# A change to a kernel

A Trainium2 kernel in raw Bass. Each change is traced through the code before it is run; then its result is given, and at the end why.

## The inputs

From the reference program:

~~~python
kernel_name = 'mk_adaln_d2_jaxref_r8_f7acf5'
~~~

The reference program's inputs, by name, type and shape:

~~~text
L0_attn_x: float32 [2, 1024, 256]
L0_attn_Wq: float32 [256, 256]
L0_attn_bq: float32 [256]
L0_attn_Wk: float32 [256, 256]
L0_attn_bk: float32 [256]
L0_attn_Wv: float32 [256, 256]
L0_attn_bv: float32 [256]
L0_ffn_gate_w: float32 [64, 256]
L0_ffn_gu_w: float32 [64, 128, 256]
L0_ffn_dp_w: float32 [64, 256, 64]
L0_ffn_sh_gate_w: float32 [64, 256]
L0_ffn_sh_up_w: float32 [64, 256]
L0_ffn_sh_down_w: float32 [256, 64]
L0_ffn_sh_gate1_w: float32 [1, 256]
L0_c: float32 [2, 256]
L0_wmod: float32 [256, 1536]
L1_attn_W_query: float32 [256, 256]
L1_attn_W_key: float32 [256, 256]
L1_attn_W_value: float32 [256, 256]
L1_attn_W_out: float32 [256, 256]
L1_attn_b_out: float32 [256]
L1_ffn_W_q: float32 [256, 128]
L1_ffn_keys: float32 [2, 64, 64]
L1_ffn_down_embed: float32 [512, 256]
L1_ffn_up_embed: float32 [512, 256]
L1_ffn_gate_w: float32 [256, 1024]
L1_ffn_up_w: float32 [256, 1024]
L1_ffn_down_w: float32 [1024, 256]
L1_c: float32 [2, 256]
L1_wmod: float32 [256, 1536]
~~~

## The kernel

This version passes the check below. Parts that the changes do not touch are left out, as marked.

~~~python
from contextlib import ExitStack
import concourse.bass as bass
from concourse import mybir
F32 = mybir.dt.float32
F32R = mybir.dt.float32r
BF16 = mybir.dt.bfloat16
U32 = mybir.dt.uint32
I32 = mybir.dt.int32
F16 = mybir.dt.float16
ALU = mybir.AluOpType
ACT = mybir.ActivationFunctionType
AX = mybir.AxisListType
P = 128
BATCH, SEQ, D = 2, 1024, 256
T = BATCH * SEQ
NT = T // P
TB = SEQ // P
KC = D // P
GW = 512
NG = T // GW
GB = SEQ // GW
EPS = 1e-5
E0, I0, TOPK = 64, 64, 8
SLOTS = (T * TOPK + E0 * (P - 1)) // P
UNITS0 = (SLOTS + 1) // 2
HEADS, HD = 16, 16
# ... lines 27 to 30 left out
SHIFT_A, SCALE_A, GATE_A, SHIFT_B, SCALE_B, GATE_B = range(6)
HQ = 4
MASKED = -1.0e30
REPLACED = -3.0e38
C_ID, C_MS, C_MT, C_N = 0, 128, 256, 384
# ... lines 36 to 43 left out
        self.sem, self.n = sem, 0
# ... lines 45 to 47 left out
def build(nc, a):
    ctx = ExitStack()
    held = []
    def sem(name):
        held.append(nc.alloc_semaphore(name=name))
        return held[-1]
# ... lines 54 to 59 left out
    with ctx:
# ... lines 61 to 64 left out
        ps = ctx.enter_context(nc.psum_tensor("ps", [P, 8, GW], F32))
        consts = sb(ctx, "consts", [P, C_N])
        cbf = sb(ctx, "cbf", [P, 384], BF16)
        x_tok = sb(ctx, "x_tok", [P, NT, D])
# ... lines 69 to 75 left out
        half = sb(ctx, "minus_half", [P, NT])
# ... lines 77 to 80 left out
        ident = consts[:, C_ID:C_ID + P]
        ident_b = cbf[:, 0:P]
        mask_s = cbf[:, P:2 * P]
# ... lines 84 to 113 left out
        def ln_modulate(layer, shift, scale, g, bank):
            for c in range(KC):
                last = nc.scalar.activation(h_t[:, c, g * GW:(g + 1) * GW], ps[:, bank + c, :], ACT.Identity,
                                            bias=mod_col(layer, shift, c, g // GB),
                                            scale=mod_col(layer, scale, c, g // GB))
            return last
        def high_h(layer, shift, scale, g, bank):
            for c in range(KC):
                last = nc.scalar.activation(h_hi[:, c, g * GW:(g + 1) * GW], ps[:, bank + c, :], ACT.Identity,
                                            bias=mod_col(layer, shift, c, g // GB),
                                            scale=mod_col(layer, scale, c, g // GB))
# ... lines 125 to 162 left out
        def ffn(tag, layer, pairs, w_ap, weighted, raw_in, homes, side=None, prepare=None, kept_out=None,
                ahead=None, tail=None, front=None, s_wst=None, spare=None):
            with ExitStack() as st:
# ... lines 166 to 195 left out
                with nc.Block() as block:
                    @block.sync
                    def _(sp):
                        def load(b, q, slot):
# ... lines 200 to 207 left out
                            if weighted:
                                if fixed and q == 0:
                                    sp.wait_ge(s_wst, 16 * GB * (b + 1))
# ... lines 211 to 215 left out
                                for e in range(2):
                                    row = wt_dram[bass.ds(rows_at[e], 1), b * SEQ:(b + 1) * SEQ]
                                    sp.dma_start(wbc[e * (P // 2):(e + 1) * (P // 2), slot, :],
                                                 row.to_broadcast([P // 2, SEQ])).then_inc(wb_in[slot], 16)
# ... lines 220 to 392 left out
                    def _(dve):
# ... lines 394 to 414 left out
                        def add_back(b):
                            for t in range(TB):
                                dve.wait_ge(s_tr, b * TB + t + 1)
                                nc.vector.tensor_tensor(x_tok[:, b * TB + t, :], ps[:, 4 + t % 4, 0:D],
                                                        x_tok[:, b * TB + t, :], ALU.add).then_inc(s_add, 1)
# ... lines 420 to 500 left out
        late = swap[:, 3 * KC * D:3 * KC * D + 2 * TB * TOPK + D]
        late_weight = late[:, 0:TB * TOPK].rearrange("p (t k) -> p t k", t=TB)
        late_slot = late[:, TB * TOPK:2 * TB * TOPK].bitcast(I32)
        late_gate = late[:, 2 * TB * TOPK:]
        with ExitStack() as st:
# ... lines 506 to 534 left out
            s_proj, s_pev_a, s_pev_d, s_cb = [sem(n) for n in ("a_proj", "a_pev_act", "a_pev_dve", "a_cb")]
# ... lines 536 to 540 left out
            with nc.Block() as block:
# ... lines 542 to 570 left out
                def _(act):
# ... lines 572 to 582 left out
                    for g in range(NG):
                        if g + 1 < NG:
                            modulate(g + 1)
                        for m in range(KC):
                            act.wait_ge(s_proj, 6 * g + m + 1)
# ... lines 588 to 590 left out
                def _(dve):
# ... lines 592 to 614 left out
                    for g in range(NG):
# ... lines 616 to 618 left out
                        for m in range(KC):
                            dve.wait_ge(s_proj, 6 * g + 2 + m + 1)
                            nc.vector.tensor_scalar(kt[:, m, g * GW:(g + 1) * GW], ps[:, 4 + m, :],
                                                    bqk[:, 1, m:m + 1], None, ALU.add).then_inc(s_pev_d, 1)
                        for m in range(2):
                            dve.wait_ge(s_proj, 6 * g + 4 + m + 1)
# ... lines 625 to 637 left out
                def _(pool):
                    nc.gpsimd.memset(half[:, :], -0.5).then_inc(s_half, 1)
# ... lines 640 to 650 left out
                def _(pe):
# ... lines 652 to 665 left out
                    for g in range(NG):
# ... lines 667 to 681 left out
                        for w in range(2):
                            for m in range(KC):
# ... lines 684 to 687 left out
                                last.then_inc(s_proj, 1)
                        for m in range(2):
# ... lines 690 to 700 left out
                            last.then_inc(s_proj, 1)
# ... lines 702 to 707 left out
            s_sc, s_mx, s_exp, s_pt, s_ptd, s_pta, s_av, s_out = [sem(n) for n in
# ... lines 709 to 781 left out
            s_ac, s_w1, s_wmod1, s_mod1, s_modf, s_modr = [sem(f"d_{n}") for n in ("sum", "w1", "wmod1", "mod1", "mod1_out", "mod1_ready")]
# ... lines 783 to 789 left out
            with nc.Block() as block:
# ... lines 791 to 824 left out
                def _(pe):
# ... lines 826 to 865 left out
                    def turned(g):
# ... lines 867 to 1004 left out
                def _(act):
# ... lines 1006 to 1014 left out
                    def exponentials(g):
                        act.wait_ge(s_exi, g + 1)
                        nc.scalar.activation(ex[:, 4 * g:4 * g + 4, :], ex[:, 4 * g:4 * g + 4, :], ACT.Exp)
                        nc.scalar.activation(esg[:, 4 * g:4 * g + 4], lg[:, 4 * g:4 * g + 4, E0], ACT.Exp,
                                             scale=-1.0).then_inc(s_exd, 1)
                    for t in range(NT + 1):
                        if t < NT:
                            n = (t % TB + 1) * P
                            act.wait_ge(s_mx, t + 1)
# ... lines 1024 to 1064 left out
                    def hits(t):
                        act.wait_ge(s_dist, t + 1)
                        nc.scalar.activation(op16[t % 3][:, KP:, :], op16[t % 3][:, KP:, :], ACT.Relu, bias=1.0,
                                             scale=-1.0).then_inc(s_opa, 1)
                    def shared_out(t):
                        act.wait_ge(s_shd_p, t + 1)
                        nc.scalar.activation(xn[:, t, :], ps[:, S_BANK0[t % 4], 0:D], ACT.Copy,
                                             scale=esg[:, t:t + 1]).then_inc(s_she, 1)
# ... lines 1073 to 1109 left out
                def _(dve):
# ... lines 1111 to 1148 left out
                    for t in range(NT + 1):
                        if t < NT:
# ... lines 1151 to 1155 left out
                            nc.vector.tensor_scalar(nmx[:, t:t + 1], mx[:, t:t + 1], -(D ** -0.5), None,
                                                    ALU.mult).then_inc(s_mx, 1)
# ... lines 1158 to 1288 left out
                    def guarded(part):
                        step = mod_link(dve)
                        dve.wait_ge(s_modf, 12 * part + 12)
# ... lines 1292 to 1318 left out
                    dve.wait_ge(s_early, GB)
# ... lines 1320 to 1384 left out
        rzb0 = sb(ctx, "rzb0", [P, KC, SEQ])
        wo = sb(ctx, "wo", [P, KC, D])
        bo = sb(ctx, "bo", [P, KC])
        s_wo = sem("f_wo")
        NU = BATCH * HEADS
        NV = NU // HQ
        KR = 6 * HD
        KM = KR + 3
        STORED = 16 * 2 * HQ
        s_last = [sem("f_last0"), sem("f_last1")]
        cx = raw[:, :, :].rearrange("p q n -> p (q n)")[:, 0:2 * SEQ].rearrange("p (a n) -> p a n", a=2)
        def store_last(engine, half, heads=range(HQ)):
            v, b, cols = NV - 1, BATCH - 1, slice(half * GW, (half + 1) * GW)
            for h in heads:
                u = (v * HQ + h) % HEADS
                at = slice((u % TB) * HD, (u % TB + 1) * HD)
                for dst, r in ((cxt, 32 * h), (zb, 32 * h + HD)):
                    engine.dma_start(dst[at, u // TB, b * SEQ + half * GW:b * SEQ + (half + 1) * GW].bitcast(F32),
                                 cx[r:r + HD, v % 2, cols]).then_inc(s_last[half], 16)
# ... lines 1404 to 1412 left out
        with ExitStack() as vst:
            vs = sb(vst, "v_ones", [P, NU, TB, 2 * HD])
            qk = sb(vst, "qk", [P, 2, 2 * HQ, SEQ], BF16)
            qk_t = h_t[:, :, :].bitcast(BF16).rearrange("p k (s h n) -> p (k s) h n", s=1, h=HQ)
            qs = [qk[:, 0, 0:HQ, :], qk[:, 0, HQ:, :], qk_t[:, 0]]
            ks = [qk[:, 1, 0:HQ, :], qk[:, 1, HQ:, :], qk_t[:, 1]]
# ... lines 1419 to 1422 left out
            causal = sb(vst, "causal", [P, SEQ])
            qk_in = [sem(f"f_qk{i}") for i in range(3)]
            s_sts = [sem(f"e_st{i}") for i in range(4)]
            def load_qk(sp, v):
                slot = v % 3
                rows = qk_dram.rearrange("w n (u d) t -> w n d u t", d=HD)
                for r, n in ((0, 3), (3, 2), (5, 1)):
                    for i in range(n):
                        at = slice(r + i, KR, 6)
                        sp.dma_start(qs[slot][at, :, :],
                                     rows[0, i, :, v * HQ:(v + 1) * HQ, :]).then_inc(qk_in[slot], 16)
                        sp.dma_start(ks[slot][at, :, :],
                                     rows[1, 3 - n, :, v * HQ:(v + 1) * HQ, :]).then_inc(qk_in[slot], 16)
            rest = rzb0[:, :, :].rearrange("p k (r n) -> p (k r) n", n=GW)
# ... lines 1437 to 1446 stand in the diff
                m, w = divmod(j % 4, 2)
                return GB + (j - NJ) // 4, w, m
            def projected(j):
                b, n = divmod(j, 4 * GB)
                m, n = divmod(n, 2 * GB)
                return b * GB + n // 2, n % 2, m
# ... lines 1453 to 1456 left out
            with ExitStack() as st:
                tiles = [(0, j) for j in range(4)] + [(1, j) for j in range(8)]
                NTI = len(tiles)
# ... lines 1460 to 1466 stand in the diff
                entries = []
                for v in range(NV + 1):
# ... lines 1469 to 1477 stand in the diff
                ahead = place[0, HQ * TB] + 1 + EARLY
                counted = [n for n, (v, i) in enumerate(entries) if not isinstance(i, tuple)] + [len(entries)]
                due = [counted[min(len(counted) - 1, ahead + (at * 3 + min(h, 2) + 1) * (HQ * TB + 1) // (3 * NTI)
                                   + min(LEAD, at * LEAD // NTI))] for at in range(NV * NTI) for h in range(HQ)]
                p_pre = xn[:, :, :].rearrange("p (r a) d -> p r (a d)", a=2)
                p_post = rzb0[:, :, :].rearrange("p k (r n) -> p (k r) n", n=GW)
                diagonal = [n for n, (g, j) in enumerate(tiles) if j >= 4 * g]
# ... lines 1485 to 1493 left out
                masked = sb(st, "masked", [P, 2, SEQ])
                s_si, s_mx, s_dch, s_mp, s_rows, s_st, s_exp, s_av, s_cx, s_fill, s_msk = [sem(f"f_{n}") for n in
# ... lines 1496 to 1499 left out
                for n, (v, i) in enumerate(entries):
# ... lines 1501 to 1503 left out
                    s_at.append(first)
                    s_wide = wide
                    taken = range(first, first + (2 if wide else 1))
                    s_free.append(max((s_used[p] for p in taken if s_used[p] is not None), default=None))
                    for p in taken:
# ... lines 1509 to 1526 stand in the diff
                with nc.Block() as block:
                    @block.sync
                    def _(sp):
                        def rows(v):
                            slot = v % 3
                            sp.wait_ge(s_mx, place[v, HQ * TB] + 1)
                            sp.dma_start(qs[slot][KR:KM, :, :].rearrange("p h (i q) -> p (h i) q", q=P),
                                         mrow[:, :]).then_inc(s_rows, 16)
                        def store(v):
                            b = v // (NV // BATCH)
                            sp.wait_ge(s_cx, 2 * (v + 1))
                            for h in range(HQ):
# ... lines 1539 to 1541 left out
                                for dst, r in ((cxt, 32 * h), (zb, 32 * h + HD)):
                                    sp.dma_start(dst[at, k, b * SEQ:(b + 1) * SEQ].bitcast(F32),
                                                 cx[r:r + HD, v % 2, :]).then_inc(s_cst[v % 2], 16)
                        def store_parts(j):
                            g, w, m = projected(j) if j < NJ else late_projected(j)
                            b, col = g // GB, (g % GB) * GW
                            sp.wait_ge(s_p3, j + 1)
                            sp.dma_start(qk_dram[w, :, b * D + m * P:b * D + (m + 1) * P, col:col + GW]
                                         .rearrange("n p c -> p n c"), parts[:, j % 4]).then_inc(s_sts[j % 4], 16)
                        for j in range(NJ):
# ... lines 1552 to 1557 left out
                        sp.wait_ge(s_proj, NJ)
                        rows(0)
                        sp.wait_ge(s_vp, TB // 2)
# ... lines 1561 to 1563 left out
                        for v in range(NV):
                            if v and v + 2 < NV and v + 2 != NV // BATCH:
                                sp.wait_ge(s_st, v * STEPS)
                                load_qk(sp, v + 2)
                            if v + 2 == NV // BATCH:
                                for j in range(NJ, 2 * NJ):
                                    store_parts(j)
                                for i in range(4):
                                    sp.wait_ge(s_sts[i], 16 * NG)
                                sp.wait_ge(s_st, v * STEPS)
# ... lines 1574 to 1581 stand in the diff
                                rows(v + 1)
                        sp.wait_ge(s_cx, 2 * NV - 1)
                        store_last(sp, 0)
                    @block.gpsimd
                    def _(pool):
                        fetched = [0]
                        def fetch(count):
# ... lines 1589 to 1602 stand in the diff
                                                    ALU.subtract).then_inc(s_p3, 1)
                        fetch(5)
                        for j in range(NJ):
                            pool.wait_ge(s_p2, j + 1)
                            if j >= 4:
                                pool.wait_ge(s_sts[j % 4], 16 * (j // 4))
                            nc.gpsimd.tensor_tensor(part3[:, j % 4, :], rest[:, j % 4, :], part2[:, j % 4, :],
                                                    ALU.subtract).then_inc(s_p3, 1)
# ... lines 1611 to 1623 stand in the diff
                                pool.wait_ge(s_exp, (at + 1) * HQ)
                                here = p_tiles(at)[:, :, 0:P]
# ... lines 1626 to 1644 stand in the diff
                    @block.tensor
                    def _(pe):
                        def max_item(v, n):
                            at = place[v, n]
                            bank = row_bank(at)
                            if at == 0:
                                pe.wait_ge(s_h, GB - 1)
                                pe.wait_ge(s_v, NT // BATCH // 2)
                            if s_free[at] is not None:
                                pe.wait_ge(s_mx, s_free[at] + 1)
# ... lines 1655 to 1657 left out
                            if n == HQ * TB:
                                pe.wait_ge(s_mp, v + 1)
                                nc.tensor.transpose(ps[0:3 * HQ * TB, bank, 0:64].bitcast(BF16), mparts[:, :],
                                                    ident_b).then_inc(s_si, 1)
# ... lines 1662 to 1664 left out
                            h, i = divmod(n, TB)
                            k = (i + 1) * P
                            for lo in range(0, k, GW):
                                wd = min(GW, k - lo)
                                out = ps[:, bank + lo // GW, 0:wd]
                                last = nc.tensor.matmul(out, qs[v % 3][0:KR, h, i * P:(i + 1) * P],
                                                        ks[v % 3][0:KR, h, lo:lo + wd], start=True, stop=True)
                            last.then_inc(s_si, 1)
                        def st_tile(v, n, h):
                            g, j = tiles[n]
                            q0 = max(4 * g, j)
                            wd = width(n)
                            s = (v * NTI + n) * HQ + h
                            if n == 0 and h == 0:
# ... lines 1679 to 1688 stand in the diff
                            last = nc.tensor.matmul(out, ks[v % 3][0:KM, h, j * P:(j + 1) * P],
                                                    qs[v % 3][0:KM, h, q0 * P:q0 * P + wd], start=True, stop=True)
                            last.then_inc(s_st, 1)
                        def av_tiles(at):
                            v, n = divmod(at, NTI)
                            g, j = tiles[n]
                            off = (max(4 * g, j) - 4 * g) * P
                            if j == 0 and at:
                                pe.wait_ge(s_cx, 2 * v + g)
# ... lines 1698 to 1705 stand in the diff
                                pe.wait_ge(s_exp, (at + 1) * HQ)
                            for h in range(HQ):
                                last = nc.tensor.matmul(ps[32 * h:32 * h + 32, AV, off:GW], vs[:, v * HQ + h, j, :],
# ... lines 1709 to 1713 left out
                        def product(j, k):
# ... lines 1715 to 1721 left out
                            if k == KC - 1:
                                ins.then_inc(s_proj, 1)
                        def valued(t, banked):
                            if banked:
                                pe.wait_ge(s_rest, banked)
                            for k in range(KC):
                                last = nc.tensor.matmul(v_psum(t), h_t[:, k, t * P:(t + 1) * P],
                                                        wqkv1[:, 2, k, :], start=k == 0, stop=k == KC - 1)
# ... lines 1730 to 1743 stand in the diff
                            else:
                                for t in range(TB + 2 * which, TB + 2 * which + 2):
                                    for k in range(KC):
                                        last = nc.tensor.matmul(ps[:, bank, (t % 2) * D:(t % 2 + 1) * D],
                                                                late_h[:, k, t % 4 * P:(t % 4 + 1) * P],
                                                                wqkv1[:, 2, k, :], start=k == 0, stop=k == KC - 1)
                            last.then_inc(s_si, 1)
                        transposed(1)
                        for j in range(NJ):
                            for k in range(KC):
                                product(j, k)
# ... lines 1755 to 1757 left out
                        for n, e in enumerate(entries[0:ahead]):
                            max_item(*e)
                        for at in range(NV * NTI):
                            v, n = divmod(at, NTI)
                            for h in range(HQ):
                                st_tile(v, n, h)
                                for e in entries[done:due[at * HQ + h]]:
# ... lines 1765 to 1768 left out
                        for at in range(NV * NTI - LAG, NV * NTI):
                            av_tiles(at)
                    @block.scalar
                    def _(act):
                        def context(v, g):
                            act.wait_ge(s_av, v * NTI + (4 if g == 0 else NTI))
# ... lines 1775 to 1780 left out
                        def first(j):
                            act.wait_ge(s_proj, j + 1)
                            if j >= 4:
                                act.wait_ge(s_sts[j % 4], 16 * (j // 4))
                            nc.scalar.copy(part1[:, j % 4, :], ps[:, 2 + j % 4, :]).then_inc(s_p1, 1)
# ... lines 1786 to 1794 stand in the diff
                        def values_out(g):
                            for t in range(4 * g, 4 * g + 4):
                                act.wait_ge(s_vp, 2 * g + (t % 4) // 2 + 1)
                                nc.scalar.copy(v_tile(t), v_bank(t)).then_inc(s_v, 1)
                        modulate(1)
                        split(0)
# ... lines 1801 to 1806 stand in the diff
                            v, n = divmod(at, NTI)
                            w = width(n)
# ... lines 1809 to 1814 left out
                            for h in range(HQ):
                                s = at * HQ + h
# ... lines 1817 to 1822 stand in the diff
                        def maximum(v, n):
                            at = place[v, n]
# ... lines 1825 to 1831 stand in the diff
                                    dve.wait_ge(s_rows, 16 * v)
                                nc.vector.tensor_copy(mrow[:, :], ps[0:3 * HQ * TB, bank, 0:64].bitcast(BF16))\
                                    .then_inc(s_mx, 1)
# ... lines 1835 to 1837 left out
                            if at >= 2:
                                dve.wait_ge(s_mx, at - 1)
                            nc.vector.tensor_tensor_reduce(
                                masked[:, at % 2, 0:k], ps[:, bank:bank + (k + GW - 1) // GW, :]
                                .rearrange("p a n -> p (a n)")[:, 0:k],
                                causal[:, SEQ - k:SEQ], 1.0, REPLACED, ALU.add, ALU.max,
                                accum_out=hmax[:, v % 2, n:n + 1]).then_inc(s_mx, 1)
                        def minus_max(v):
                            m = hmax[:, v % 2, :]
                            part = [mparts[:, n * HQ * TB:(n + 1) * HQ * TB] for n in range(3)]
# ... lines 1848 to 1850 left out
                            dve.wait_ge(s_mx, place[v, HQ * TB - 1] + 1)
                            if v:
                                dve.wait_ge(s_si, place[v - 1, HQ * TB] + 1)
                            link(nc.vector.tensor_scalar(part[0], m, -1.0, None, ALU.mult), 0)
                            link(nc.vector.scalar_tensor_tensor(hrest[:, :], m, -1.0, part[0], ALU.mult, ALU.subtract), 1)
                            link(nc.vector.tensor_copy(part[1], hrest[:, :]), 2)
                            nc.vector.tensor_tensor(part[2], hrest[:, :], part[1], ALU.subtract).then_inc(s_mp, 1)
                        def remainder(j):
                            dve.wait_ge(s_p1, j + 1)
                            if j >= 4:
                                dve.wait_ge(s_p3, j - 3)
# ... lines 1862 to 1879 stand in the diff
                                dve.wait_ge(s_p3, NJ + 4)
                            for t in range(4 * g, 4 * g + 4):
# ... lines 1882 to 1888 stand in the diff
                            if kind == "product":
                                j = which
                                dve.wait_ge(s_sts[j % 4], 16 * (j // 4))
                                nc.vector.tensor_copy(part1[:, j % 4, :], ps[:, bank, :]).then_inc(s_late_p1, 1)
                                dve.wait_ge(s_late_p1, j - NJ + 1)
                                if j >= NJ + 2:
                                    dve.wait_ge(s_p3, j - 1)
                                return nc.vector.tensor_tensor(late_rest[:, j % 2, :], ps[:, bank, :],
                                                               part1[:, j % 4, :], ALU.subtract)
                            for t in range(TB + 2 * which, TB + 2 * which + 2):
# ... lines 1899 to 1916 stand in the diff
                            if n == HQ * TB - 1:
                                minus_max(v)
                        dve.wait_ge(s_st, (NV - 2) * STEPS)
                        for i in range(2):
                            dve.wait_ge(s_cst[i], STORED * (NV // BATCH // 2))
                        link = chain("f_norm", dve)
                        for g in range(GB):
                            normed(g, link)
                        for i in range(2):
                            dve.wait_ge(s_cst[i], STORED * (NV // 2 - 1))
                        for g in range(GB, NG):
                            normed(g, link, (0,))
                        dve.wait_ge(s_cst[0], STORED * (NV // 2))
                        dve.wait_ge(s_last[0], STORED)
                        normed(GB, link, (1,))
        with ExitStack() as keep:
# ... lines 1933 to 1945 left out
            with ExitStack() as mid:
# ... lines 1947 to 1971 left out
                eqs = [sb(mid, "eq", [P, NKEY, TOPK])[:, :, :],
                       wo[:, :, :].rearrange("p k n -> p (k n)").rearrange("p (n j) -> p n j", j=TOPK)]
# ... lines 1974 to 1993 left out
                def front_tensor(pe, u):
                    def projected(g, bank):
                        for m in range(KC):
                            for k in range(KC):
                                last = nc.tensor.matmul(ps[:, bank + m, :], wo[:, k, m * P:(m + 1) * P],
                                                        h_t[:, k, g * GW:(g + 1) * GW], start=k == 0, stop=k == KC - 1)
                        last.then_inc(s_o, 1)
                    def back(g, bank):
                        pe.wait_ge(s_gate, g + 1)
                        for i in range(2):
                            for t in range(2):
                                for c in range(KC):
                                    at = (2 * i + t) * P
                                    last = nc.tensor.transpose(ps[:, bank + i, t * D + c * P:t * D + (c + 1) * P],
                                                               out_t[:, g % 2, c, at:at + P], ident)
                            last.then_inc(s_tr, 1)
                    def turned(g, bank):
# ... lines 2011 to 2069 left out
                def front_scalar(act, u, weights):
                    def gated(g, bank):
# ... lines 2072 to 2074 left out
                        for m in range(KC):
                            last = nc.scalar.activation(out_t[:, g % 2, m, :], ps[:, bank + m, :], ACT.Identity,
                                                        bias=bg[:, m, g // GB:g // GB + 1],
                                                        scale=mod_col(1, GATE_A, m, g // GB))
# ... lines 2079 to 2111 left out
                def front_vector(dve, at):
# ... lines 2113 to 2129 left out
                    if at == 0:
# ... lines 2131 to 2141 left out
                        normed(GB + 1, link, (1,)).then_inc(s_cn, 1)
# ... lines 2143 to 2284 left out
            with ExitStack() as st:
# ... lines 2286 to 2313 left out
                with nc.Block() as block:
                    @block.sync
                    def _(sp):
                        for i in range(NP):
                            b, t = divmod(2 * i, TB)
                            sp.wait_ge(s_add, i + 1)
                            sp.dma_start(a["out"][b, t * P:(t + 2) * P, :].rearrange("(t p) d -> p t d", p=P),
                                         x_tok[:, 2 * i:2 * i + 2, :]).then_inc(s_store, 16)
# ... lines 2322 to 2356 left out
                    def _(dve):
# ... lines 2358 to 2364 left out
                        def masked(j):
# ... lines 2366 to 2391 left out
                        def add(i):
                            dve.wait_ge(s_tr, i + 1)
                            nc.vector.tensor_tensor(x_tok[:, 2 * i:2 * i + 2, :],
                                                    ps[:, back_bank(i), :].rearrange("p (t d) -> p t d", t=2),
                                                    x_tok[:, 2 * i:2 * i + 2, :], ALU.add).then_inc(s_add, 1)
# ... lines 2397 to 2429 left out
                    def _(pe):
# ... lines 2431 to 2487 left out
                        def back(i):
# ... lines 2489 to 2553 left out
    for half in range(2):
# ... lines 2555 to 2583 left out
~~~

## The check

Each version is built for the chip and then run in the instruction-level simulator with its race detector on. The run must end, and the outputs must be finite and agree with the reference within bounds. A version can fail by a data race, a semaphore race, a deadlock, NaN or inf, wrong values, a read of memory that it has not written, or a refusal by the build. The simulator fills memory that was never written with NaN and refuses most reads of bytes that still belong to an earlier tile.

## Change 1, to the kernel above

~~~diff
--- before.py
+++ after.py
@@ -1437,10 +1437,12 @@
             late_h = sb(vst, "late_h", [P, KC, GW])
             late_rows = sb(vst, "late_rows", [P, 4, D])
             late_rest = late_rows[:, :, :].rearrange("p (r a) d -> p r (a d)", a=2)
+            diags = [late_h[:, :, :].rearrange("p k (i n) -> p (k i) n", n=P),
+                     late_rows[:, :, :].rearrange("p t (i n) -> p (t i) n", n=P)]
             s_ln, s_lnt, s_h, s_proj, s_vp, s_p1, s_rest, s_p2, s_p3, s_v, s_ones = [sem(f"e_{n}") for n in
                 ("ln", "lnt", "h", "proj", "vproj", "p1", "rest", "p2", "p3", "v", "ones")]
             s_back = [sem(f"e_back{n}") for n in range(2)]
-            s_sum, s_late_p1, s_late_p2 = [sem(f"e_{n}") for n in ("sum", "late_p1", "late_p2")]
+            s_late_p1, s_late_p2, s_diag, s_summed = [sem(f"e_{n}") for n in ("late_p1", "late_p2", "diagonals", "summed")]
             NJ = 4 * GB
             back = vs[:, HEADS:].rearrange("p u t n -> p (u t n)").rearrange("p (s k d) -> p s k d", s=2, k=TOPK)
             def late_projected(j):
@@ -1460,7 +1462,8 @@
                 STEPS = NTI * HQ
                 LAG = 2
                 EARLY, LATE_ROWS, LEAD = 5, 3, 9
-                LATE_V, FIRST_LATE = NV // BATCH - 1, (2, 14)
+                SUM_AFTER = {(0, 0): 0, (0, 4): 1, (0, 18): 2, (1, 2): 3, (1, 15): 4, (1, 24): 5, (2, 9): 6, (2, 20): 7}
+                LATE_AFTER = {(2, 24 + i): (0, i) for i in range(8)} | {(3, 4 + i): (1, i) for i in range(8)}
                 late_items = [[("turned", GB + g, c) for c in range(KC)]
                               + [("product", j, None) for j in range(NJ + 4 * g, NJ + 4 * g + 4)]
                               + [("value", p, None) for p in range(2 * g, 2 * g + 2)] for g in range(GB)]
@@ -1469,9 +1472,11 @@
                     for n in range(HQ * TB):
                         if v < NV:
                             entries.append((v, n))
-                            if v == LATE_V:
-                                entries.extend((v, late_items[g][n - FIRST_LATE[g]]) for g in range(GB)
-                                               if 0 <= n - FIRST_LATE[g] < len(late_items[g]))
+                            if (v, n) in SUM_AFTER:
+                                entries.append(("late", ("sum", SUM_AFTER[v, n], None)))
+                            if (v, n) in LATE_AFTER:
+                                g, i = LATE_AFTER[v, n]
+                                entries.append(("late", late_items[g][i]))
                         if v and n == (LATE_ROWS if v > 1 else 0):
                             entries.append((v - 1, HQ * TB))
                 place = {e: n for n, e in enumerate(entries)}
@@ -1509,18 +1514,18 @@
                         s_used[p] = n
                 row_bank = lambda at: S_RING[s_at[at]]
                 ST, AV = 2, 5
-                FETCHED = {(0, 0): 2, (0, 1): 2, (0, 2): 2, (0, 3): 6, (0, 8): 2, (0, 9): 2, (0, 10): 2, (0, 11): 2,
-                           (1, 0): 2, (1, 1): 2, (1, 2): 2, (1, 3): 6}
-                LATE_POW = ((0, 3), (1, 10))
-                SUMMED = {(1, 6): 10, (1, 12): 11, (1, 20): 12, (2, 5): 13, (2, 18): 14, (2, 24): 15}
-                LATE_STATS = {(1, 14): GB, (2, 25): GB + 1}
-                LATE_ROWS_AT = {(1, 24): GB, (3, 12): GB + 1}
+                FETCHED = {(0, 0): 4, (0, 1): 3, (0, 2): 3, (0, 3): 8, (0, 8): 2, (0, 9): 2, (0, 10): 2, (0, 11): 4}
+                LATE_POW = ((0, 9), (1, 3))
+                LATE_STATS = {(1, 6): GB, (2, 21): GB + 1}
+                LATE_ROWS_AT = {(2, 22): GB, (3, 2): GB + 1}
+                DIAG_AT = {(0, n): (4 + i // 2, i % 2) for i, n in enumerate((0, 1, 2, 3, 5, 6, 8, 9))}
+                def late_place(kind, which, c=None):
+                    return place["late", (kind, which, c)] + 1
                 PARTED = {}
                 for j in range(NJ, 2 * NJ):
-                    index = place[LATE_V, ("product", j, None)]
+                    index = place["late", ("product", j, None)]
                     at = next(n for n, d in enumerate(due) if d > index) // HQ
-                    PARTED.setdefault(divmod(next(n for n in range(at, NV * NTI) if n % NTI in diagonal), NTI),
-                                      []).append(j)
+                    PARTED.setdefault(divmod(max(n for n in range(at) if n % NTI in diagonal), NTI), []).append(j)
                 def width(n):
                     g, j = tiles[n]
                     return (4 * g + 4 - max(4 * g, j)) * P
@@ -1574,8 +1579,7 @@
                                 load_qk(sp, v + 2)
                             if v:
                                 store(v - 1)
-                            if v == NV // BATCH:
-                                sp.wait_ge(s_sum, TB)
+                            if v == 0:
                                 sp.dma_start(wo[:, :, :], a["wo1"].rearrange("(k p) n -> p k n", p=P)).then_inc(s_wo, 16)
                                 sp.dma_start(bo[:, :], a["bo1"]).then_inc(s_wo, 16)
                             if v + 1 < NV:
@@ -1589,14 +1593,14 @@
                             for n in range(fetched[0], fetched[0] + count):
                                 t, k = divmod(n, TOPK)
                                 if k == 0 and t >= 2:
-                                    pool.wait_ge(s_sum, t - 1)
+                                    pool.wait_ge(s_si, late_place("sum", t - 2))
                                 nc.gpsimd.indirect_dma_start(
                                     back[:, t % 2, k, :], None, y_dram,
                                     bass.IndirectOffsetOnAxis(ap=late_slot[:, n:n + 1].bitcast(U32), axis=0))\
                                     .then_inc(s_back[t % 2], 16)
                             fetched[0] += count
                         def late_parts(j):
-                            pool.wait_ge(s_mx, place[LATE_V, ("product", j, None)] + 1)
+                            pool.wait_ge(s_mx, late_place("product", j))
                             nc.gpsimd.tensor_copy(part2[:, j % 4, :], late_rest[:, j % 2, :]).then_inc(s_late_p2, 1)
                             pool.wait_ge(s_late_p2, j - NJ + 1)
                             nc.gpsimd.tensor_tensor(part3[:, j % 4, :], late_rest[:, j % 2, :], part2[:, j % 4, :],
@@ -1611,13 +1615,7 @@
                             fetch(1)
                         fetch(3)
                         nc.gpsimd.memset(vs[:, 0:HEADS, :, HD:], 1.0).then_inc(s_ones, 1)
-                        pool.wait_ge(s_p3, NJ)
-                        pool.wait_ge(s_ones, 1)
-                        nc.gpsimd.memset(ks[0][KR:KM, :, :], 1.0).then_inc(s_ones, 1)
-                        pool.wait_ge(s_ones, 2)
-                        pool.wait_ge(s_vp, TB // 2)
-                        pool.wait_ge(s_proj, NJ)
-                        fetch(2 * TOPK)
+                        fetch(2 * TOPK + 4)
                         for v in range(NV):
                             for n in diagonal:
                                 at = v * NTI + n
@@ -1626,19 +1624,14 @@
                                 nc.gpsimd.affine_select(here, here, pattern=[[0, HQ], [1, P]], base=0,
                                                         channel_multiplier=-1, compare_op=ALU.is_ge,
                                                         fill=0.0).then_inc(s_msk, 1)
-                                if v == 0 and n in diagonal[2:4]:
-                                    other = 1 + diagonal[2:4].index(n)
-                                    pool.wait_ge(s_msk, diagonal.index(n) + 1)
-                                    nc.gpsimd.memset(ks[other][KR:KM, :, :], 1.0).then_inc(s_fill, 1)
-                                    pool.wait_ge(s_fill, other)
                                 if (v, n) in FETCHED:
                                     fetch(FETCHED[v, n])
                                 if (v, n) == LATE_POW[0]:
                                     ln_pool(pool, 2, (GB,))
                                 if (v, n) == LATE_POW[1]:
                                     ln_pool(pool, 2, (GB + 1,))
-                                if (v, n) == (1, 11):
-                                    pool.wait_ge(s_sum, TB)
+                                if (v, n) == (1, 3):
+                                    pool.wait_ge(s_mx, late_place("sum", TB - 1))
                                     nc.gpsimd.memset(vs[:, HEADS:, :, HD:], 1.0).then_inc(s_ones, 1)
                                 for j in PARTED.get((v, n), ()):
                                     late_parts(j)
@@ -1679,10 +1672,11 @@
                                 pe.wait_ge(s_rows, 16 * (v + 1))
                             if s == 0:
                                 pe.wait_ge(s_rest, NJ)
-                                pe.wait_ge(s_ones, 2)
+                                pe.wait_ge(s_ones, 1)
+                                pe.wait_ge(s_fill, 1)
                                 pe.wait_ge(s_v, TB)
                             if s in (STEPS, 2 * STEPS):
-                                pe.wait_ge(s_fill, s // STEPS)
+                                pe.wait_ge(s_fill, s // STEPS + 1)
                             if s >= 3:
                                 pe.wait_ge(s_exp, s - 2)
                             out = ps[:, ST + s % 3, 0:wd]
@@ -1698,8 +1692,8 @@
                             if at == 0:
                                 pe.wait_ge(s_v, TB)
                             if at == NV // BATCH * NTI:
-                                pe.wait_ge(s_mx, place[LATE_V, ("value", TB // 2 - 1, None)] + 1)
-                                pe.wait_ge(s_ones, 3)
+                                pe.wait_ge(s_mx, late_place("value", TB // 2 - 1))
+                                pe.wait_ge(s_ones, 2)
                             if n in diagonal:
                                 pe.wait_ge(s_msk, v * len(diagonal) + diagonal.index(n) + 1)
                             else:
@@ -1730,14 +1724,20 @@
                             if t % 2:
                                 last.then_inc(s_vp, 1)
                         def late_item(bank, kind, which, c):
-                            if kind == "turned":
+                            if kind == "sum":
+                                pe.wait_ge(s_diag, 2 * which + 2)
+                                pe.wait_ge(s_back[which % 2], 16 * TOPK * (which // 2 + 1))
+                                for k in range(TOPK):
+                                    last = nc.tensor.matmul(ps[:, bank, 0:D], diags[which % 2][:, k, :],
+                                                            back[:, which % 2, k, :], start=k == 0, stop=k == TOPK - 1)
+                            elif kind == "turned":
                                 pe.wait_ge(s_ln, which - GB + 1)
                                 for i in range(4):
                                     last = nc.tensor.transpose(ps[:, bank, i * P:(i + 1) * P],
                                                                late_rows[:, i, c * P:(c + 1) * P], ident)
                             elif kind == "product":
                                 g, w, m = late_projected(which)
-                                pe.wait_ge(s_mx, place[LATE_V, ("turned", g, KC - 1)] + 1)
+                                pe.wait_ge(s_mx, late_place("turned", g, KC - 1))
                                 for k in range(KC):
                                     last = nc.tensor.matmul(ps[:, bank, :], wqkv1[:, w, k, m * P:(m + 1) * P],
                                                             late_h[:, k, :], start=k == 0, stop=k == KC - 1)
@@ -1786,9 +1786,18 @@
                         def second(j):
                             act.wait_ge(s_rest, j + 1)
                             nc.scalar.copy(part2[:, j % 4, :], rest[:, j % 4, :]).then_inc(s_p2, 1)
+                        def diagonals(n, half):
+                            if n >= 2 and half == 0:
+                                act.wait_ge(s_si, late_place("sum", n - 2))
+                            for k in range(4 * half, 4 * half + 4):
+                                last = nc.scalar.activation(diags[n % 2][:, k, :], ident, ACT.Copy,
+                                                            scale=late_weight[:, n, k:k + 1])
+                            last.then_inc(s_diag, 1)
                         def split(g):
                             for j in range(4 * g, 4 * g + 4):
                                 first(j)
+                                if j % 2:
+                                    diagonals(g, j // 2 % 2)
                                 if j % 4:
                                     second(j - 1)
                             second(4 * g + 3)
@@ -1801,6 +1810,9 @@
                         split(1)
                         for g in range(GB):
                             values_out(g)
+                        for n in range(2, 4):
+                            for part in range(2):
+                                diagonals(n, part)
                         nc.scalar.activation(unread[:, :], consts[:, 0:1], ACT.Exp)
                         act.wait_ge(s_p3, NJ)
                         for at in range(NV * NTI):
@@ -1817,6 +1829,8 @@
                                 act.wait_ge(s_st, s + 1)
                                 nc.scalar.activation(p_tile(at, h)[:, 0:w], ps[:, ST + s % 3, 0:w], ACT.Exp,
                                                      scale=HD ** -0.5).then_inc(s_exp, 1)
+                            if (v, n) in DIAG_AT:
+                                diagonals(*DIAG_AT[v, n])
                         context(NV - 1, 1)
                     @block.vector
                     def _(dve):
@@ -1825,7 +1839,7 @@
                             bank = row_bank(at)
                             dve.wait_ge(s_si, at + 1)
                             if isinstance(n, tuple):
-                                late_out(bank, *n).then_inc(s_mx, 1)
+                                late_out(at, bank, *n).then_inc(s_mx, 1)
                                 return
                             if n == HQ * TB:
                                 if v:
@@ -1862,18 +1876,6 @@
                             nc.vector.tensor_tensor(rest[:, j % 4, :], ps[:, 2 + j % 4, :], part1[:, j % 4, :],
                                                     ALU.subtract).then_inc(s_rest, 1)
                         e_link = chain("e_dve", dve)
-                        def summed(t):
-                            n = t - TB
-                            row = wo[:, n % 2, :]
-                            dve.wait_ge(s_back[n % 2], 16 * TOPK * (n // 2 + 1))
-                            e_link(nc.vector.tensor_scalar(row, back[:, n % 2, 0, :], late_weight[:, n, 0:1], None,
-                                                           ALU.mult))
-                            for k in range(1, TOPK):
-                                e_link(nc.vector.scalar_tensor_tensor(row, back[:, n % 2, k, :],
-                                                                      late_weight[:, n, k:k + 1], row,
-                                                                      ALU.mult, ALU.add))
-                            e_link(nc.vector.tensor_tensor(row, row, late_gate, ALU.mult))
-                            nc.vector.tensor_tensor(x_tok[:, t, :], x_tok[:, t, :], row, ALU.add).then_inc(s_sum, 1)
                         def normed_late(g):
                             dve.wait_ge(s_rstd, 2 * NG + g + 1)
                             if g > GB:
@@ -1882,7 +1884,15 @@
                                 last = nc.vector.tensor_scalar(late_rows[:, t % 4, :], x_tok[:, t, :], mv[:, t, 0:1],
                                                                rstd[:, t:t + 1], ALU.subtract, ALU.mult)
                             last.then_inc(s_ln, 1)
-                        def late_out(bank, kind, which, c):
+                        def late_out(at, bank, kind, which, c):
+                            if kind == "sum":
+                                t = TB + which
+                                if at >= 2:
+                                    dve.wait_ge(s_mx, at - 1)
+                                row = masked[:, at % 2, 0:D]
+                                nc.vector.tensor_tensor(row, ps[:, bank, 0:D], late_gate, ALU.mult).then_inc(s_summed, 1)
+                                dve.wait_ge(s_summed, which + 1)
+                                return nc.vector.tensor_tensor(x_tok[:, t, :], x_tok[:, t, :], row, ALU.add)
                             if kind == "turned":
                                 return nc.vector.tensor_scalar(late_h[:, c, :], ps[:, bank, :], mod_col(1, SCALE_A, c, which // GB),
                                                                mod_col(1, SHIFT_A, c, which // GB), ALU.mult, ALU.add)
@@ -1899,18 +1909,19 @@
                                 last = nc.vector.tensor_copy(v_tile(t), ps[:, bank, (t % 2) * D:(t % 2 + 1) * D]
                                                              .rearrange("p (h d) -> p h d", h=HEADS))
                             return last
+                        for n in range(2):
+                            nc.vector.memset(ks[n][KR:KM, :, :], 1.0).then_inc(s_fill, 1)
+                        nc.vector.memset(causal[:, 0:SEQ - P], 0.0)
+                        e_link(nc.vector.tensor_copy(causal[:, SEQ - P:SEQ], mask_s))
                         for j in range(NJ):
                             remainder(j)
-                        nc.vector.memset(causal[:, 0:SEQ - P], 0.0)
-                        e_link(nc.vector.tensor_copy(causal[:, SEQ - P:SEQ], mask_s))
-                        summed(TB)
-                        summed(TB + 1)
                         for v, n in entries:
                             maximum(v, n)
-                            if (v, n) in SUMMED:
-                                summed(SUMMED[v, n])
+                            if (v, n) == (1, 8):
+                                dve.wait_ge(s_vp, TB // 2)
+                                nc.vector.memset(ks[2][KR:KM, :, :], 1.0).then_inc(s_fill, 1)
                             if (v, n) in LATE_STATS:
-                                dve.wait_ge(s_sum, 4 * (LATE_STATS[v, n] - GB) + 4)
+                                dve.wait_ge(s_mx, late_place("sum", 4 * (LATE_STATS[v, n] - GB) + 3))
                                 ln_stats(LATE_STATS[v, n], e_link)
                             if (v, n) in LATE_ROWS_AT:
                                 normed_late(LATE_ROWS_AT[v, n])
~~~

### Trace

**Step 1, the hunks in order.**
- `diags`: eight 128-wide views of `late_h` and of `late_rows`. `s_sum` goes; `s_diag` and `s_summed` arrive.
- `SUM_AFTER`/`LATE_AFTER` put eight "sum" and sixteen late entries into `entries`, keyed `("late", ...)`.
- New `FETCHED`, `LATE_POW`, `LATE_STATS`, `LATE_ROWS_AT`, `DIAG_AT` and `PARTED` (`max` below `at`).
- SP: `wo`/`bo` load at v = 0.
- Pool: `fetch` waits on `s_si`; the `ks` memsets and the waits on `s_p3`, `s_ones`, `s_vp`, `s_proj` go; ones memset at (1, 3).
- PE: the sum is eight matmuls into a ring bank; waits on `s_fill` 1, 2, 3 and `s_ones` 1, 2.
- ACT: `diagonals` in `split`, before the first Exp, and after tiles in `DIAG_AT`.
- DVE: `summed` goes; `late_out` handles "sum"; `ks` memsets on `s_fill`; `causal` is filled earlier.

**Step 2, shapes and operands.** NT=16, TB=8, KC=2, NJ=8, NTI=12, STEPS=48. `late_h` is 2×512 = 8×128 and `late_rows` is 4×256 = 8×128. `back` is 16·8·32 = 4096 = 2·8·256 elements. A diagonal matrix is its own transpose, so `diags.T @ back` gives weight times row, and the accumulation over k gives the sum. Output is 256 fp32 columns in one bank, `start` on k=0 only. ACT `Copy` with a `[P,1]` scale is already used in `shared_out`. The DVE memset starts at partition 96 with three rows.

**Step 3, fetch total.** The old table sums to 32 with 16 before it, leaving 16 earlier (5+8+3). New: 16+20+(4+3+3+8+2+2+2+4 = 28) = 64. All eight sets of eight rows are fetched.

**Step 4, entry indices.** v=0 has 32 items and 3 sums. (1,0)=35, (0,32)=36, sum 3 = 39, so `ahead` = 42. Further: sum 4 = 53, sum 5 = 63, (1,32)=75, sum 6 = 82, sum 7 = 94, (2,22)=96, products 8..11 = 103, 105, 107, 109, (2,32)=118, products 12..15 = 124, 126, 128, 130.

**Step 5, do sums 0 to 3 deadlock before the first score tile?** Sum 0 needs `s_diag` 2 (j=1 and j=3 of `split(0)`) and rows 0..7. Sum 1 needs `s_diag` 4 and rows 8..15. ACT then runs `diagonals(2, 0)`, waiting for sum 0; `max_item` at 0 needs `s_v` 4, which `values_out(0)` supplies earlier. Pool row 16 waits for sum 0, row 24 for sum 1, row 32 for sum 2, all within the first 42 entries. Nothing circular is found.

**Step 6, sums 4 to 7.** From `due`, sum 4 is issued at tile 2, h=0. It needs `s_diag` 10, after ACT tile 1, and rows 32..39, finished at pool (0,0). Sum 5 comes at tile 4 and needs diagonals after tile 3 and rows to 47, fetched at (0,3); row 48 there follows 47 and waits for sum 4. Sum 6 at tile 10 needs rows to 55, fetched at (0,8). Sum 7 at tile 13 needs row 63 from (0,11). `diagonals(7, 0)` at tile 8 waits for sum 5, already issued.

**Step 7, does pool stall masks?** Pool (1,3) is tile 15; its mask comes before its waits. The wait for sum 7 is met from tile 13. `ln_pool` for GB+1 needs the statistics after (2,21), index 95, also tile 13. Products 8, 9, 10 are issued at tile 15 and map to pool (1,2); the mask of tile 15 is not needed until its PV product, two tiles later. Product 11 (tile 16) and 12, 13, 14 (tiles 19, 20, 20) map to (1,3). Product 15, tile 21, maps to (1,8). Pool's next mask is tile 20, used by the product at about tile 22, after product 14 is issued.

**Step 8, does SP hold DVE at product 12?** DVE waits `s_sts[0]` ≥ 48, so part 8 must be stored. SP reaches those stores after `rows(2)`, which waits `s_mx` 119; index 118 precedes 124. The DVE wait at (3,2) for `s_p3` 12 depends on pool's part 11 alone, which comes from index 109. `load_qk(4)` waits `s_st` 96, tile 24, while its first item falls at about tile 29. No cycle arises there.

**Step 9, overlays.** `diagonals(n, 0)` for n ≥ 2 waits for sum n−2, closing the overwrite. `normed_late(GB)` writes `late_rows` after (2,22), when DVE has waited `s_si` past sum 7. "turned" writes `late_h` at index 99, past sum 6 at 82. The ones memset over `back` waits `s_mx` of sum 7, and the late values come later on DVE. Row t+2 of `back` waits for sum t, so no two fetch groups share a `s_back` semaphore in flight; the Trainium skill's DMA page warns of exactly that sharing.

**Step 10, DVE scratch.** Sum writes `masked[:, at % 2, 0:D]` after `s_mx` ≥ at−1, so item at−2 is done; `s_summed` orders the multiply before the add, as the skill's VectorE page requires for a read after a write. Every entry increments `s_mx` once. Statistics wait for the last sum of their four tiles.

**Step 11, moved fills.** `s_fill` is 1 and 2 at the start, 3 after (1,8). `ks[2]` lies in `h_t`; DVE waits `s_vp` 4, and its `s_si` wait follows the products, which PE completes in order. PE reads at s = 0, 48, 96 with waits 1, 2, 3. The lost pool waits guarded nothing else printed: ACT itself waits `s_p3` NJ before the P tiles. `s_ones` reaches 2, matching its wait. `causal` is copied through `e_link` before the first maximum. Early `ks` and `causal` writes rest on those tiles having no earlier user in the left-out lines.

**Step 12, `wo` at v = 0.** Its only other user in this phase was `summed`, now removed; `eqs` and `projected` come later. `s_wo` still reaches the same 32.

**Step 13, weighing.** No fault was found. The riskiest access is ACT rewriting `diags` while PE reads them, closed by `act.wait_ge(s_si, late_place("sum", n - 2))`. The most fragile timing is pool's chain of waits at (1,3), which clears about two tiles before the next mask is needed. Residual doubt lies in left-out lines such as the ring assignment and early users of `qk`. The forecast is a pass.

Verdict before the run: it passes the check (chance of passing: 80 in 100).

### Result

The version passed the check.

## Why change 1 passed

A near version deadlocked:

~~~text
DeadlockException: Deadlock detected!
simulate(): machine quiescent with 24 timeline(s) still parked — deadlock:
  core 0 I-10145: parked on SemWait { wait: SyncWait { sync_type: semaphore, id: 139, ant_name: Some("f_exp"), wait_mode: sem_ge_imm, wait_value: Some(84), wait_reg: None }, receive_overhead_ns: 35 }
  core 0 I-10954: parked on SemWait { wait: SyncWait { sync_type: semaphore, id: 134, ant_name: Some("f_mx"), wait_mode: sem_ge_imm, wait_value: Some(118), wait_reg: None }, receive_overhead_ns: 12 }
[cut]
~~~

From that version to this one:

~~~diff
--- before.py
+++ after.py
@@ -1526,6 +1526,5 @@
                     index = place["late", ("product", j, None)]
                     at = next(n for n, d in enumerate(due) if d > index) // HQ
-                    PARTED.setdefault(divmod(next(n for n in range(at, NV * NTI) if n % NTI in diagonal), NTI),
-                                      []).append(j)
+                    PARTED.setdefault(divmod(max(n for n in range(at) if n % NTI in diagonal), NTI), []).append(j)
                 def width(n):
                     g, j = tiles[n]
~~~

The narrow place is Pool's in-order queue. DVE, in `normed_late(GB + 1)` after item (2nd key) `(3, 2)`, index 116, executes `dve.wait_ge(s_p3, NJ + 4)`, so it needs part 12 of `s_p3`, made from product 11. Product 11 has index 109, and `due` issues it at tile 16. The near version parted it at the first diagonal tile from 16 on, tile 20. There Pool first waits `pool.wait_ge(s_exp, (at + 1) * HQ)`, which is 84: the value in the message.

DVE had then made `s_mx` 117. The other message line waits for `f_mx` 118, likely PE's `pe.wait_ge(s_mx, s_free[at] + 1)` for a ring bank; the ring lines are left out. `due` issues items 118 to 124 in tiles 18 and 19, so PE stops before the scores of tile 20. ACT cannot raise `s_exp` to 84, Pool cannot make the part, and DVE cannot go on.

The passing line, `max(n for n in range(at) if n % NTI in diagonal)`, puts product 11 at tile 15, `(1, 3)`. Pool's exp wait there is 64, which needs only the scores up to tile 15. Rule, from the code: work that an in-order queue owes to an earlier item must not stand behind a wait that needs a later one.

The trace in hindsight. The forecast was right. Steps 7 and 8 decided it: "Product 11 (tile 16)" mapped to (1,3), and "the DVE wait at (3,2) for `s_p3` 12 depends on pool's part 11 alone". Step 8 did not say why tile 20 would be too late. Recounted: fetches 16 + 20 + 28 = 64; indices 39, 53, 63, 82, 94, 109 and 124; issue tiles 15, 16, 19, 20, 20 and 21 for the products; rows(2) at 119. The pass settles in the simulator the doubts about the ring assignment and about earlier users of `ks` and `causal`, which steps 11 and 13 rested on left-out lines. It settles nothing about the chip.

To carry over. When side work is hung on tiles of an in-order queue, compute the tile at which its input is issued and check that its place comes before any tile whose own wait needs the consumer of that work.
